# A change to a kernel

A Trainium2 kernel in raw Bass. Each change is traced through the code before it is run; then its result is given, and at the end why.

## The inputs

From the reference program:

~~~python
kernel_name = 'mk_xattn_ffn_d2_seqx_r8_1f18a5'
~~~

The reference program's inputs, by name, type and shape:

~~~text
x: float32 [8, 128, 128]
ctx_768: float32 [8, 128, 96]
L0_xattn_Wq: float32 [128, 128]
L0_xattn_bq: float32 [128]
L0_xattn_Wkv: float32 [256, 96]
L0_xattn_bkv: float32 [256]
L0_xattn_Wo: float32 [128, 128]
L0_xattn_bo: float32 [128]
L0_ffn_router_w: float32 [8, 128]
L0_ffn_expert_fc: float32 [8, 128, 512]
L0_ffn_expert_proj: float32 [8, 128, 512]
L1_xattn_Wq: float32 [128, 128]
L1_xattn_bq: float32 [128]
L1_xattn_Wk: float32 [96, 128]
L1_xattn_bk: float32 [128]
L1_xattn_Wv: float32 [96, 128]
L1_xattn_bv: float32 [128]
L1_xattn_Wo: float32 [128, 128]
L1_xattn_bo: float32 [128]
L1_ffn_Wg: float32 [128, 8]
L1_ffn_bg: float32 [8]
L1_ffn_W1: float32 [8, 128, 256]
L1_ffn_b1: float32 [8, 256]
L1_ffn_W2: float32 [8, 256, 128]
L1_ffn_b2: float32 [8, 128]
~~~

## The kernel

This version passes the check below. Parts that the changes do not touch are left out, as marked.

~~~python
import concourse.bass as bass
from concourse import mybir
from contextlib import ExitStack
import math
B, L, D = 8, 128, 128
M, DC = 128, 96
H, DH = 16, 8
E = 8
F0, F1 = 4 * D, 2 * D
N = B * L
P = 128
C0, C1 = F0 // P, F1 // P
HB = B // 2
HT = (N // 2 + E * (P - 1)) // P
TILES = 2 * HT
XS_PARTS = [(0, 2), (2, 6), (6, HT)]
SCALE = float(DH) ** -0.5
CLAMP = 10000.0 / SCALE
TEMP = 5.0
LAG = 5
VLAG = LAG + 1
STEPS = 2 * B + LAG + 3
PTR = 8
TRR = 4
FLOOR = 2.0 ** -96
FLOOR_SHIFT = -CLAMP + 96 * math.log(2.0) / SCALE
GATE_EPS = 1e-9
LN_EPS = 1e-5
A_COLS = dict(wk=512, wv=128, bk=4, bv=1, bq=4, wq=512)
R_COLS = dict(wo0=128, bo0=128, rw=8, wk=512, wv=128, wq=512, bq=4, bk=4, bv=1, wo1=128, bo1=128,
              wg=8, bg=8)
A_FIRST = 512 + 128 + 4 + 1
def columns(sizes):
    at, out = 0, {}
    for name, n in sizes.items():
        out[name] = (at, at + n)
        at += n
    return out, at
A_AT, A_N = columns(A_COLS)
R_AT, R_N = columns(R_COLS)
def build(nc, x_in, ctx_in, wa_in, wr_in, fc_in, proj_in, w1_in, w2_in, b2_in, out):
    fp32, bf16, i32 = mybir.dt.float32, mybir.dt.bfloat16, mybir.dt.int32
    ALU, ACT, AX = mybir.AluOpType, mybir.ActivationFunctionType, mybir.AxisListType.X
    AXY = mybir.AxisListType.XY
    slots_x = [nc.dram_tensor(f"slots_x{h}", (HT * P, D), fp32, kind="Internal").ap() for h in range(2)]
    slots_y = [nc.dram_tensor(f"slots_y{h}", (HT * P, D), fp32, kind="Internal").ap() for h in range(2)]
    ctx = ExitStack()
    with ctx:
        def sb(name, shape, dt=fp32):
            return ctx.enter_context(nc.sbuf_tensor(name, shape, dt))
        def sem(name):
            return ctx.enter_context(nc.semaphore(name))
# ... lines 53 to 55 left out
        before = sb("before", [P, P], bf16)
# ... lines 57 to 70 left out
        b2 = sb("b2", [E, D])
        def wcol(layer, name):
            if layer == 0 and name in A_AT:
                lo, hi = A_AT[name]
                return wa[:, lo:hi]
            lo, hi = R_AT[name + str(layer) if name in ("wo", "bo") else name]
            return wr[:, lo:hi]
        xr = sb("xr", [P, B, D])
# ... lines 79 to 82 left out
        vaug = sb("vaug", [P, B, H, 32])
# ... lines 84 to 87 left out
        PT = sb("PT", [P, PTR, 512])
# ... lines 89 to 91 left out
        OT = sb("OT", [P, B, L])
# ... lines 93 to 133 left out
        ps = ctx.enter_context(nc.psum_tensor("ps", [P, 8, 512], fp32))
# ... lines 135 to 143 left out
        k_ps, k_sb, v_ps, v_sb, q_ps, q_sb = (sem(n) for n in ("k_ps", "k_sb", "v_ps", "v_sb", "q_ps", "q_sb"))
        guard_in, guard_cnt, guard_tot, nan_known, ot_guarded = (
            sem(n) for n in ("guard_in", "guard_cnt", "guard_tot", "nan_known", "ot_guarded"))
        s_ps, s_top, top_clip, m_ps, m_sb = (sem(n) for n in ("s_ps", "s_top", "top_clip", "m_ps", "m_sb"))
# ... lines 148 to 157 left out
        up_ps, hT_rdy, dn_ps, x_exp = (sem(n) for n in ("up_ps", "hT_rdy", "dn_ps", "x_exp"))
        s_out = sem("s_out")
        xs_in = [[sem(f"xs_in{h}_{i}") for i in range(len(XS_PARTS))] for h in range(2)]
        b_done = sem("b_done")
        y_out = [sem(f"y_out{i}") for i in range(2)]
        gathered = [sem(f"gathered{b}") for b in range(B)]
        CONSTS = 6
        SB = lambda l, j: 4 * B * l + j + 1
        BB = lambda l, b: l * B + b + 1
        y_bank = lambda half: (4 * B + half) % 3
        K_BANK = [[0, 1, 2, 3, 4, 5, 6, 3], [4, 5, 6, 7, 4, 5, 6, 7]]
        Q_BANK = [[5, 6, 7, 3, 6, 3, 5, 4], [2, 6, 7, 1]]
        V_BANK = [[5, 4], [6, 7]]
        LN_BANK = [[4, 4], [0, 2], [1, None], [4, 5]]
        ROUTE = 1
        H_BANK, XT_BANK, Y_BANK = (3, 4), 5, 0
        RING = [{}, {}]
        for layer in range(2):
            for n in range(STEPS):
                m = n - LAG
                if layer == 1 and n == 8:
                    for i in range(4, 8):
                        RING[1]["q", i] = len(RING[1])
                if 0 <= m < 2 * B:
                    RING[layer]["st", 2 * m] = len(RING[layer])
# ... lines 183 to 189 left out
        XT_NO = lambda k, half: 2 * k + half + 1 - (k == 3)
        block = ctx.enter_context(nc.Block())
        @block.sync
        def _(sp):
# ... lines 194 to 208 left out
            def shift_rows(layer):
                for b in range(B):
                    sp.wait_ge(m_sb, BB(layer, b))
                    for k in range(4):
                        sp.dma_start(q4[DH:P:32, k, L * b:L * b + L],
                                     mT[4 * k:4 * k + 4, b % TRR, :]).then_inc(t_row[b % TRR], 16)
            shift_rows(0)
            def slots_in(h):
                sp.wait_ge(scattered[h], 16 * HB)
                for i, (lo, hi) in enumerate(XS_PARTS):
                    sp.dma_start(xs[:, HT * h + lo:HT * h + hi, :],
                                 slots_x[h].rearrange("(t p) d -> p t d", p=P)[:, lo:hi, :]).then_inc(xs_in[h][i], 16)
# ... lines 221 to 231 left out
            for half in range(2):
                sp.wait_ge(x_exp, 2 * (E - 1) + half + 1)
                sp.dma_start(out.rearrange("(b t) d -> t b d", t=L)[:, 4 * half:4 * half + 4, :],
                             xr[:, 4 * half:4 * half + 4, :]).then_inc(s_out, 16)
            sp.wait_ge(s_out, 32)
        @block.gpsimd
        def _(pool):
            count = [0]
            def link(ins):
                count[0] += 1
                ins.then_inc(pool_chain, 1)
                pool.wait_ge(pool_chain, count[0])
# ... lines 244 to 258 left out
            def rsqrt(k, half):
                pool.wait_ge(ln_var, 2 * k + half + 1)
                sl = slice(4 * half, 4 * half + 4)
                nc.gpsimd.tensor_tensor(rstd[:, sl], ve[:, sl], minus_half[:, sl], ALU.pow).then_inc(ln_rstd, 1)
            def add_bo(layer, half):
                pool.wait_ge(s_wr, 16)
                pool.wait_ge(ln_norm, 4 * layer + half + 1)
                sl = slice(4 * half, 4 * half + 4)
                nc.gpsimd.tensor_tensor(xr[:, sl, :], xr[:, sl, :],
                                        wcol(layer, "bo").unsqueeze(1).to_broadcast([P, 4, D]),
                                        ALU.add).then_inc(bo_added, 1)
# ... lines 270 to 274 left out
            def scatter(h):
                pool.wait_ge(slot_rdy, h + 1)
                pool.wait_ge(ln_norm, 3 + h)
                for b in range(HB * h, HB * h + HB):
                    pool.indirect_dma_start(slots_x[h], bass.IndirectOffsetOnAxis(slot_i[:, b:b + 1], 0),
                                            xn[:, b, :], None).then_inc(scattered[h], 16)
            def gather(h):
                pool.wait_ge(y_out[0], 16 * ((HT * (h + 1) + 1) // 2))
                pool.wait_ge(y_out[1], 16 * (HT * (h + 1) // 2))
                for b in range(HB * h, HB * h + HB):
                    pool.indirect_dma_start(yg[:, b, :], None, slots_y[h],
                                            bass.IndirectOffsetOnAxis(slot_i[:, b:b + 1], 0)).then_inc(gathered[b], 16)
# ... lines 287 to 305 left out
        def _(act):
            act.dma_start(xr[:], x_in.rearrange("(b t) d -> t b d", t=L)).then_inc(s_x, 16)
            count = [0]
            def link(ins):
                count[0] += 1
                ins.then_inc(act_chain, 1)
                act.wait_ge(act_chain, count[0])
            def ln_evac(k, half):
                act.wait_ge(ln_tr, 2 * k + half + 1)
                if k == 1 and half == 0:
                    act.wait_ge(q_ps, 8)
                if k == 2:
                    act.wait_ge(lg_ps, half + 1)
                if k == 3 and half == 0:
                    act.wait_ge(q_ps, 16)
                nc.scalar.activation(xT[:, 512 * half:512 * half + 512], ps[:, LN_BANK[k][half], :],
                                     ACT.Copy).then_inc(ln_xT, 1)
            def ln_evac_ring():
                act.wait_ge(ln_tr, 6)
                act.wait_ge(lg_ps, 2)
                nc.scalar.activation(xT[:, 512:1024], ps[:, ring_at(1, "ln"), :], ACT.Copy).then_inc(b_done, 1)
            def keys_evac(layer, i):
                act.wait_ge(k_ps, 8 * layer + i + 1)
                half, k = divmod(i, 4)
                nc.scalar.activation(k4[:, k, 512 * half:512 * half + 512], ps[:, K_BANK[layer][i], :], ACT.Identity,
                                     bias=bk4[:, layer, k:k + 1],
                                     accum_out=qk_sums[:, i:i + 1] if layer else None).then_inc(k_sb, 1)
            def queries_evac(layer, i):
                act.wait_ge(q_ps, 8 * layer + i + 1)
                half, k = divmod(i, 4)
                nc.scalar.activation(q4[:, k, 512 * half:512 * half + 512], ps[:, Q_BANK[layer][i], :], ACT.Identity,
                                     bias=wcol(layer, "bq")[:, k:k + 1],
                                     accum_out=qk_sums[:, 8 + i:9 + i] if layer else None).then_inc(q_sb, 1)
            def queries_evac_ring(i):
                act.wait_ge(q_ps, 8 + i + 1)
                nc.scalar.activation(q4[:, i % 4, 512:1024], ps[:, ring_at(1, ("q", i)), :], ACT.Identity,
                                     bias=wcol(1, "bq")[:, i % 4:i % 4 + 1],
                                     accum_out=qk_sums[:, 8 + i:9 + i]).then_inc(b_done, 1)
            def guard_evac():
                act.wait_ge(guard_tot, 1)
                nc.scalar.activation(gsb[:], ps[:, ring_at(1, "guard"), 0:B + 1], ACT.Copy).then_inc(b_done, 1)
            def attention(layer):
                def exp(j):
                    act.wait_ge(st_ps, SB(layer, j))
                    if SB(layer, j) > PTR:
                        act.wait_ge(o_ps, SB(layer, j) - PTR)
                    nc.scalar.activation(PT[:, j % PTR, :], ps[:, ring_at(layer, ("st", j)), :], ACT.Exp,
                                         scale=SCALE).then_inc(b_done, 1)
                def top_evac(b):
                    act.wait_ge(m_ps, BB(layer, b))
                    if BB(layer, b) > TRR:
                        act.wait_ge(t_row[b % TRR], 64 * ((BB(layer, b) - 1) // TRR))
                    nc.scalar.activation(mT[:, b % TRR, :], ps[0:H, 7, 384:512], ACT.Copy).then_inc(m_sb, 1)
                def o_evac(b):
                    act.wait_ge(o_ps, SB(layer, 4 * b + 3))
                    if layer * B + b >= 2:
                        act.wait_ge(t_ps, layer * B + b - 1)
                    nc.scalar.activation(osb[:, b % 2, :], ps[:, 6, 0:256], ACT.Copy).then_inc(o_sb, 1)
                for n in range(STEPS):
                    m = n - LAG
                    if layer == 1 and n == 8:
                        for i in range(4, 8):
                            queries_evac_ring(i)
                    if 0 <= m < 2 * B:
                        exp(2 * m)
                    if n % 2 == 0 and 2 <= n <= 2 * B:
                        top_evac(n // 2 - 1)
                    if 0 <= m < 2 * B:
                        exp(2 * m + 1)
                    if layer == 0 and n < 2:
                        keys_evac(0, 4 + 2 * n)
                        keys_evac(0, 5 + 2 * n)
                    if layer == 0 and n == 2:
                        ln_evac(0, 1)
                    if layer == 0 and n in (3, 4):
                        queries_evac(0, 2 * n - 2)
                        queries_evac(0, 2 * n - 1)
                    if layer == 1 and n == 7:
                        ln_evac_ring()
                    if layer == 1 and n == 10:
                        guard_evac()
                    b, last = divmod(n - VLAG, 2)
                    if last and 0 <= b < B:
                        o_evac(b)
                    if layer == 0 and n == 18:
                        ln_evac(1, 0)
            act.wait_ge(s_wa, 16)
            act.wait_ge(dve_const, 1)
            for i in range(4):
                keys_evac(0, i)
            ln_evac(0, 0)
            for i in range(4):
                queries_evac(0, i)
            attention(0)
            def fc_copy(t):
                expert = act.value_load(eid[0:1, t:t + 1], min_val=0, max_val=E - 1)
                if t >= 2:
                    act.wait_ge(h_ps, t - 1)
                nc.scalar.activation(fcb[:, t % 2, :], fc[:, bass.ds(expert, 1), :].rearrange("p a f -> p (a f)"),
                                     ACT.Copy).then_inc(fc_rdy, 1)
            for i in range(6):
                keys_evac(1, i)
            ln_evac(1, 1)
            keys_evac(1, 6)
            keys_evac(1, 7)
            act.wait_ge(eid_rdy, 1)
            act.wait_ge(s_fc, 32)
            fc_copy(0)
            fc_copy(1)
            for t in range(TILES):
                act.wait_ge(h_ps, t + 1)
                if t >= 2:
                    act.wait_ge(h_sq, t - 1)
                nc.scalar.activation(hr[:, t % 2, :], ps[:, H_BANK[t % 2], :], ACT.Relu).then_inc(h_relu, 1)
                if t + 2 == HT:
                    act.wait_ge(eid_rdy, 2)
# ... lines 422 to 436 left out
            def gates_evac():
                act.wait_ge(gT_ps, 1)
                nc.scalar.activation(gT[:].rearrange("p b l -> p (b l)"), ps[0:E, 6:8, :].rearrange("p a n -> p (a n)"),
                                     ACT.Copy).then_inc(gT_sb, 1)
            for e in range(E):
                act.wait_ge(s_w12[e % 2], 32 * (e // 2 + 1))
# ... lines 443 to 452 left out
        def _(dve):
            count = [0]
            def link(ins):
                count[0] += 1
                ins.then_inc(dve_chain, 1)
                dve.wait_ge(dve_chain, count[0])
            def ln_stats(k, half):
                bs = range(4 * half, 4 * half + 4)
                sl = slice(4 * half, 4 * half + 4)
                for b in bs:
                    ins = nc.vector.bn_stats(stats[:, b, :], xr[:, b, :])
                link(ins)
                for b in bs:
                    ins = nc.vector.bn_aggr(mv[:, b, :], stats[:, b, :])
                link(ins)
                nc.vector.tensor_scalar(ve[:, sl], mv[:, sl, 1], LN_EPS, None, ALU.add).then_inc(ln_var, 1)
            def ln_normalise(k, half):
                dve.wait_ge(ln_rstd, 2 * k + half + 1)
                if k == 2:
                    dve.wait_ge(scattered[half], 16 * HB)
                if k in (1, 3):
                    dve.wait_ge(ln_tr, 2 * k - 1 + half)
                for b in range(4 * half, 4 * half + 4):
                    ins = nc.vector.tensor_scalar(xn[:, b, :], xr[:, b, :], mv[:, b, 0:1], rstd[:, b:b + 1],
                                                  ALU.subtract, ALU.mult)
                ins.then_inc(ln_norm, 1)
            def v_evac(layer, half):
                dve.wait_ge(v_ps, 2 * layer + half + 1)
                src = ps[:, V_BANK[layer][half], :].rearrange("p (q g x) -> p q g x", g=4, x=16)
                dst = vaug[:].rearrange("p b (c j g) x -> p (b c) j g x", c=2, j=2)
                for j in range(2):
                    ins = nc.vector.tensor_copy(dst[:, 8 * half:8 * half + 8, j, :, 8 * j:8 * j + 8],
                                                src[:, :, :, 8 * j:8 * j + 8])
                ins.then_inc(v_sb, 1)
            def attention(layer):
                def tops(j):
                    dve.wait_ge(s_ps, SB(layer, j))
                    b, g = divmod(j, 4)
                    nc.vector.tensor_reduce(mx[:, b, g:H:4], ps[:, j % 3, :].rearrange("p (k m) -> p k m", m=M),
                                            axis=AX, op=ALU.max).then_inc(s_top, 1)
                def clip_tops(b):
                    dve.wait_ge(s_top, SB(layer, 4 * b + 3))
                    link(nc.vector.tensor_scalar(mx[:, b, :], mx[:, b, :], -CLAMP, CLAMP, ALU.max, ALU.min))
                    nc.vector.tensor_scalar(mx[:, b, :], mx[:, b, :], FLOOR_SHIFT, None, ALU.max).then_inc(top_clip, 1)
                def norm(b):
                    dve.wait_ge(t_ps, BB(layer, b))
                    t = ps[:, 7, 0:256].rearrange("p (q x) -> p q x", x=32)
                    link(nc.vector.reciprocal(rc[:, b % 2, :].rearrange("p (q j) -> p q j", j=2), t[:, :, 16:18]))
                    if layer * B + b >= 2:
                        dve.wait_ge(a_ps, layer * B + b - 1)
                    nc.vector.tensor_tensor(
                        att[:, b % 2, :].rearrange("p (q j d) -> p q j d", j=2, d=DH),
                        t[:, :, 0:16].rearrange("p q (j d) -> p q j d", d=DH),
                        rc[:, b % 2, :].rearrange("p (q j) -> p q j", j=2).unsqueeze(3).to_broadcast([P, 8, 2, DH]),
                        ALU.mult).then_inc(att_sb, 1)
                def ot(b):
                    dve.wait_ge(a_ps, BB(layer, b))
                    ins = nc.vector.tensor_scalar(OT[:, b, :], ps[:, 7, 256:384], wcol(layer, "bv"), None, ALU.add)
                    ins.then_inc(ot_sb, 1)
                def guarded(half):
                    dve.wait_ge(ot_sb, BB(1, 4 * half + 3))
                    sl = slice(4 * half, 4 * half + 4)
                    nc.vector.copy_predicated(OT[:, sl, :], nan_any[:, 0:1].unsqueeze(2).to_broadcast([P, 4, L]),
                                              vmean[:, sl].unsqueeze(2).to_broadcast([P, 4, L])).then_inc(ot_guarded, 1)
                def add_and_stats(half):
                    dve.wait_ge(y_ps, 2 * layer + half + 1)
                    dve.wait_ge(bo_added, 2 * layer + half + 1)
                    sl = slice(4 * half, 4 * half + 4)
                    link(nc.vector.tensor_tensor(xr[:, sl, :], ps[:, y_bank(half), :].rearrange("p (b d) -> p b d", b=4),
                                                 xr[:, sl, :], ALU.add))
                    ln_stats(2 * layer + 1, half)
                for n in range(STEPS):
                    if n < 2 * B:
                        tops(2 * n)
                        tops(2 * n + 1)
                    if layer == 0 and n in (2, 3):
                        v_evac(0, n - 2)
                    if layer == 1 and n == 4:
                        moe_add(1)
                        ln_stats(2, 1)
                    if layer == 1 and n == 6:
                        ln_normalise(2, 1)
                    if layer == 1 and n == 9:
                        guard_count()
                    if layer == 1 and n == 11:
                        guard_means()
                    b, odd = divmod(n, 2)
                    if layer == 1 and odd and b < B:
                        clip_tops(b)
                    if n == 16:
                        add_and_stats(0)
                    if layer == 0 and n == 18:
                        ln_normalise(1, 0)
                    if not odd and VLAG + 2 <= n <= VLAG + 2 * B:
                        norm((n - VLAG - 2) // 2)
                    if odd and VLAG + 3 <= n <= VLAG + 1 + 2 * B:
                        ot((n - VLAG - 3) // 2)
                    if layer == 1 and n in (15, 23):
                        guarded(n // 16)
                    if layer == 0 and n == 20:
                        choose(0)
                    if layer == 0 and n == 21:
                        place(0)
                if layer == 1:
                    ln_normalise(3, 0)
                add_and_stats(1)
                ln_normalise(2 * layer + 1, 1)
            def guard_count():
                dve.wait_ge(b_done, ring_no(1, ("q", 7)))
                link(nc.vector.tensor_tensor(tn2[:], qk_sums[:], qk_sums[:], ALU.not_equal))
                nc.vector.tensor_reduce(nan_rows[:], tn2[:], axis=AX, op=ALU.add).then_inc(guard_cnt, 1)
            def guard_means():
                dve.wait_ge(b_done, ring_no(1, "guard"))
                nc.vector.tensor_scalar(vmean[:], gsb[:, 0:B], 1.0 / M, wcol(1, "bv"), ALU.mult, ALU.add).then_inc(nan_known, 1)
                nc.vector.tensor_scalar(nan_any[:], gsb[:, B:B + 1], 0.5, None, ALU.is_gt).then_inc(nan_known, 1)
                dve.wait_ge(nan_known, 2)
            def moe_add(half):
                for b in range(HB * half, HB * half + HB):
                    dve.wait_ge(gathered[b], 16)
                    ins = nc.vector.tensor_tensor(xr[:, b, :], xr[:, b, :], yg[:, b, :], ALU.add)
                link(ins)
            def first_max(src, top, onehot, bs=slice(0, B)):
                n = bs.stop - bs.start
                link(nc.vector.tensor_reduce(top[:, bs], src[:, bs, :], axis=AX, op=ALU.max))
                link(nc.vector.tensor_tensor(eq[:, bs, :], src[:, bs, :], top[:, bs].unsqueeze(2).to_broadcast([P, n, E]), ALU.is_equal))
                link(nc.vector.tensor_tensor(eq[:, bs, :], eq[:, bs, :], rank_down[:].unsqueeze(1).to_broadcast([P, n, E]), ALU.mult))
                link(nc.vector.tensor_reduce(lgm[:, bs], eq[:, bs, :], axis=AX, op=ALU.max))
                return nc.vector.tensor_tensor(onehot[:, bs, :], eq[:, bs, :], lgm[:, bs].unsqueeze(2).to_broadcast([P, n, E]), ALU.is_equal)
            def choose(h):
                bs = slice(HB * h, HB * h + HB)
                dve.wait_ge(lg_ps, h + 1)
                link(nc.vector.tensor_copy(lg[:, bs, :], ps[:, ROUTE, 0:E * HB].rearrange("p (b e) -> p b e", e=E)))
                first_max(lg, m1, oh, bs).then_inc(oh_rdy, 1)
            def place(h):
                bs = slice(HB * h, HB * h + HB)
                dve.wait_ge(cum_ps, h + 1)
                link(nc.vector.tensor_scalar(tiles_i[:, h, :], ps[:, ROUTE, 96:104], float(P - 1), None, ALU.add))
                link(nc.vector.tensor_scalar(tiles_i[:, h, :], tiles_i[:, h, :], 7, None, ALU.logical_shift_right))
                link(nc.vector.tensor_copy(tiles_f[:, h, :], tiles_i[:, h, :]))
                link(nc.vector.tensor_tensor(upsel[:, h], upto[:], tiles_f[:, h, :].unsqueeze(1).to_broadcast([P, E, E]), ALU.mult))
                link(nc.vector.tensor_reduce(ends[:, h, :], upsel[:, h], axis=AX, op=ALU.add))
                link(nc.vector.tensor_tensor(base[:, h, :], ends[:, h, :], tiles_f[:, h, :], ALU.subtract))
                link(nc.vector.tensor_scalar(base[:, h, :], base[:, h, :], float(P), None, ALU.mult))
                link(nc.vector.tensor_tensor(oh2[:, bs, :], ps[:, ROUTE, 64:96].rearrange("p (b e) -> p b e", e=E),
                                             base[:, h, :].unsqueeze(1).to_broadcast([P, HB, E]), ALU.add))
                link(nc.vector.tensor_tensor(oh2[:, bs, :], oh2[:, bs, :], oh[:, bs, :], ALU.mult))
                link(nc.vector.tensor_reduce(slot_f[:, bs], oh2[:, bs, :], axis=AX, op=ALU.add))
                nc.vector.tensor_copy(slot_i[:, bs], slot_f[:, bs]).then_inc(slot_rdy, 1)
                link(nc.vector.tensor_tensor(cmp[:, h], ends[:, h, :].unsqueeze(1).to_broadcast([P, HT, E]),
                                             tile_no[:].unsqueeze(2).to_broadcast([P, HT, E]), ALU.is_le))
                ts = slice(HT * h, HT * h + HT)
                link(nc.vector.tensor_reduce(eid_f[:, ts], cmp[:, h], axis=AX, op=ALU.add))
                nc.vector.tensor_scalar(eid[:, ts], eid_f[:, ts], float(E - 1), None, ALU.min).then_inc(eid_rdy, 1)
            link(nc.vector.memset(vaug[:], 0.0))
            va = vaug[:].rearrange("p b (c j g) x -> p (b c) j g x", c=2, j=2)
            for j in range(2):
                nc.vector.memset(va[:, :, j, :, 16 + j:17 + j], 1.0)
            dve.wait_ge(pool_const, 1)
            link(nc.vector.tensor_reduce(shift_row[:], ident[:, DH:P:32], axis=AX, op=ALU.add))
            dve.wait_ge(s_wa, 16)
            nc.vector.tensor_scalar(bk4[:, 0, :], wcol(0, "bk"), shift_row[:, 0:1], None, ALU.subtract).then_inc(dve_const, 1)
            dve.wait_ge(s_x, 16)
            ln_stats(0, 0)
# ... lines 616 to 622 left out
            dve.wait_ge(s_wr, 16)
            nc.vector.tensor_scalar(bk4[:, 1, :], wcol(1, "bk"), shift_row[:, 0:1], None, ALU.subtract).then_inc(dve_const, 1)
            attention(0)
            choose(1)
            def xsT_evac(t):
                dve.wait_ge(xsT_ps, t + 1)
                if t >= 2:
                    dve.wait_ge(h_ps, t - 1)
                nc.vector.tensor_copy(xsT[:, t % 2, :], ps[:, XT_BANK, 0:P]).then_inc(xsT_sb, 1)
            def y_evac(t):
                dve.wait_ge(yt_ps, t + 1)
                if t >= 2:
                    dve.wait_ge(y_out[t % 2], 16 * (t // 2))
                nc.vector.tensor_copy(ys[:, t % 2, :], ps[:, Y_BANK, 0:D]).then_inc(yt_sb, 1)
            xsT_evac(0)
            for t in range(TILES):
                if t + 1 < TILES:
                    xsT_evac(t + 1)
                dve.wait_ge(h_relu, t + 1)
                if t >= 2:
                    dve.wait_ge(yt_ps, t - 1)
                nc.vector.tensor_tensor(h2[:, t % 2, :], hr[:, t % 2, :], hr[:, t % 2, :], ALU.mult).then_inc(h_sq, 1)
                if t >= 1:
                    y_evac(t - 1)
                if t == 0:
                    place(1)
                if t in (1, 2):
                    v_evac(1, t - 1)
                if t == 15:
                    moe_add(0)
                    ln_stats(2, 0)
                if t == 17:
                    ln_normalise(2, 0)
            y_evac(TILES - 1)
            attention(1)
            dve.wait_ge(lg1_ps, 1)
            link(nc.vector.tensor_tensor(lg[:], ps[:, 6, 0:64].rearrange("p (b e) -> p b e", e=E),
                                         wcol(1, "bg").unsqueeze(1).to_broadcast([P, B, E]), ALU.add))
            link(nc.vector.tensor_reduce(m1[:], lg[:], axis=AX, op=ALU.max))
            nc.vector.tensor_tensor(lg[:], lg[:], m1[:].unsqueeze(2).to_broadcast([P, B, E]), ALU.subtract).then_inc(lg1_sub, 1)
# ... lines 663 to 694 left out
        def _(pe):
            mm = nc.tensor.matmul
            def k_proj(layer, i):
                half, k = divmod(i, 4)
                mm(ps[:, K_BANK[layer][i], :], wcol(layer, "wk")[0:DC, P * k:P * k + P],
                   ctxT[:, 512 * half:512 * half + 512], start=True, stop=True).then_inc(k_ps, 1)
            def v_proj(layer, half):
                for i in range(4):
                    b = 4 * half + i
                    ins = mm(ps[:, V_BANK[layer][half], 128 * i:128 * i + 128], ctxT[:, M * b:M * b + M],
                             wcol(layer, "wv")[0:DC, :], start=True, stop=True)
                ins.then_inc(v_ps, 1)
            def ln_transpose(k, half):
                pe.wait_ge(ln_norm, 2 * k + half + 1)
                for i in range(4):
                    ins = nc.tensor.transpose(ps[:, LN_BANK[k][half], 128 * i:128 * i + 128], xn[:, 4 * half + i, :], ident[:])
                ins.then_inc(ln_tr, 1)
            def q_proj(layer, i):
                half, k = divmod(i, 4)
                if k == 0:
                    pe.wait_ge(ln_xT, 4 * layer + half + 1)
                mm(ps[:, Q_BANK[layer][i], :], wcol(layer, "wq")[:, P * k:P * k + P], xT[:, 512 * half:512 * half + 512],
                   start=True, stop=True).then_inc(q_ps, 1)
            def second_half(layer, n):
                if layer == 0 and n == 0:
                    pe.wait_ge(ln_xT, 1)
                    k_proj(0, 4)
                    pe.wait_ge(q_sb, 1)
                    k_proj(0, 5)
                if layer == 0 and n == 1:
                    pe.wait_ge(q_sb, 2)
                    k_proj(0, 6)
                    pe.wait_ge(q_sb, 4)
                    k_proj(0, 7)
                if layer == 0 and n == 2:
                    pe.wait_ge(k_sb, 5)
                    ln_transpose(0, 1)
                    pe.wait_ge(k_sb, 6)
                    v_proj(0, 0)
                if layer == 0 and n == 3:
                    pe.wait_ge(k_sb, 7)
                    q_proj(0, 4)
                    pe.wait_ge(k_sb, 8)
                    q_proj(0, 5)
                    v_proj(0, 1)
                if layer == 0 and n == 4:
                    pe.wait_ge(v_sb, 1)
                    q_proj(0, 6)
                    pe.wait_ge(v_sb, 2)
                    q_proj(0, 7)
                if layer == 1 and n == 7:
                    pe.wait_ge(b_done, ring_no(1, "ln") - 3)
                    pe.wait_ge(ln_norm, 6)
                    for i in range(4):
                        ins = nc.tensor.transpose(ps[:, ring_at(1, "ln"), 128 * i:128 * i + 128], xn[:, 4 + i, :], ident[:])
                    ins.then_inc(ln_tr, 1)
            def second_queries():
                pe.wait_ge(b_done, ring_no(1, "ln"))
                for i in range(4, 8):
                    pe.wait_ge(b_done, ring_no(1, ("q", i)) - 3)
                    mm(ps[:, ring_at(1, ("q", i)), :], wcol(1, "wq")[:, P * (i - 4):P * (i - 4) + P], xT[:, 512:1024],
                       start=True, stop=True).then_inc(q_ps, 1)
            def attention(layer):
                def scores(n):
                    b, u = divmod(n, 2)
                    if u == 0 and b % 4 == 0:
                        pe.wait_ge(k_sb, 8 * layer + b + 4)
                        if layer == 1 and b == 4:
                            pe.wait_ge(b_done, ring_no(1, ("q", 7)))
                        else:
                            pe.wait_ge(q_sb, 8 * layer + b + 4)
                    if n >= 1:
                        pe.wait_ge(s_top, SB(layer, 2 * n - 2))
                def scores_t(m):
                    b, u = divmod(m, 2)
                    if m == 0 and layer == 0:
                        pe.wait_ge(q_sb, 8)
                    if u == 0:
                        pe.wait_ge(t_row[b % TRR], 64 * ((BB(layer, b) - 1) // TRR + 1))
                    if ring_no(layer, ("st", 2 * m + 1)) > 3:
                        pe.wait_ge(b_done, ring_no(layer, ("st", 2 * m + 1)) - 3)
                def score(n, i, k):
                    b, u = divmod(n, 2)
                    r = 32 * (2 * u + i)
                    ins = mm(ps[:, (2 * n + i) % 3, P * k:P * k + P], q4[r:r + 32, k, L * b:L * b + L],
                             k4[r:r + 32, k, M * b:M * b + M], start=True, stop=True, tile_position=(r, 0))
                    if k == 3:
                        ins.then_inc(s_ps, 1)
                def score_t(m, i, k):
                    b, u = divmod(m, 2)
                    r = 32 * (2 * u + i)
                    ins = mm(ps[:, ring_at(layer, ("st", 2 * m + i)), P * k:P * k + P], k4[r:r + 32, k, M * b:M * b + M],
                             q4[r:r + 32, k, L * b:L * b + L], start=True, stop=True, tile_position=(r, 0))
                    if k == 3:
                        ins.then_inc(st_ps, 1)
                def top_transpose(b):
                    if layer == 0:
                        pe.wait_ge(s_top, SB(layer, 4 * b + 3))
                    else:
                        pe.wait_ge(top_clip, b + 1)
                    at = b - 4
                    if b == 0:
                        pe.wait_ge(q_sb, 8 * layer + 3)
                    if at >= 0:
                        pe.wait_ge(ot_sb, BB(layer, at))
# ... lines 800 to 802 left out
                def values(j):
                    b, g = divmod(j, 4)
                    c, first = g // 2, g % 2 == 0
                    if layer == 0:
                        pe.wait_ge(b_done, ring_no(0, ("st", j)))
                    else:
                        pe.wait_ge(p_clamp, j + 1)
                    if g == 0:
                        if b % 4 == 0:
                            pe.wait_ge(v_sb, 2 * layer + b // 4 + 1)
                        if b > 0:
                            pe.wait_ge(o_sb, BB(layer, b - 1))
                    for k in range(4):
                        ins = mm(ps[32 * k:32 * k + 32, 6, 128 * c:128 * c + 128], vaug[:, b, 4 * g + k, :],
                                 PT[:, j % PTR, 128 * k:128 * k + 128], start=first, stop=not first,
                                 tile_position=(0, 32 * k))
                    ins.then_inc(o_ps, 1)
                def o_transpose(b):
                    pe.wait_ge(o_sb, BB(layer, b))
                    if b + 4 <= B:
                        pe.wait_ge(m_sb, BB(layer, b + 3))
                    if b > 0:
                        pe.wait_ge(ot_sb, BB(layer, b - 1))
                    for c in range(2):
                        ins = nc.tensor.transpose(ps[:, 7, 128 * c:128 * c + 128], osb[:, b % 2, 128 * c:128 * c + 128], ident[:])
                    ins.then_inc(t_ps, 1)
                def a_transpose(b):
                    pe.wait_ge(att_sb, BB(layer, b))
                    nc.tensor.transpose(ps[:, 7, 256:384], att[:, b % 2, :], ident[:]).then_inc(a_ps, 1)
                def out_proj(half):
                    pe.wait_ge(s_wr, 16)
                    pe.wait_ge(s_top, SB(layer, 4 * B - 3 + half))
                    if layer == 0:
                        pe.wait_ge(ot_sb, BB(0, 4 * half + 3))
                    else:
                        pe.wait_ge(ot_guarded, half + 1)
                    for i in range(4):
                        ins = mm(ps[:, y_bank(half), 128 * i:128 * i + 128], OT[:, 4 * half + i, :], wcol(layer, "wo"),
                                 start=True, stop=True)
                    ins.then_inc(y_ps, 1)
                for n in range(STEPS):
                    m = n - LAG
                    if layer == 1 and n == 8:
                        second_queries()
                    if n < 2 * B:
                        scores(n)
                    if 0 <= m < 2 * B:
# ... lines 850 to 857 left out
                    if layer == 1 and n == 10:
# ... lines 859 to 861 left out
                        mm(ps[:, ring_at(1, "guard"), 0:B], wcol(1, "wv")[0:DC, :], ctxsum[:], start=True, stop=True)
                        mm(ps[:, ring_at(1, "guard"), B:B + 1], ones[:], nan_rows[:], start=True, stop=True).then_inc(guard_tot, 1)
                    odd = n % 2
                    if odd and VLAG + 3 <= n <= VLAG + 1 + 2 * B:
                        a_transpose((n - VLAG - 3) // 2)
                    if not odd and 2 <= n <= 2 * B:
                        top_transpose(n // 2 - 1)
                    second_half(layer, n)
                    if n == 16:
                        out_proj(0)
                    if 0 <= n - VLAG < 2 * B:
                        values(2 * (n - VLAG))
                        values(2 * (n - VLAG) + 1)
                    if not odd and VLAG + 2 <= n <= VLAG + 2 * B:
                        o_transpose((n - VLAG - 2) // 2)
                    if layer == 0 and n == 18:
                        ln_transpose(1, 0)
                    if layer == 0 and n == 19:
                        router(0)
                    if layer == 0 and n == 21:
                        ranks(0)
                out_proj(1)
            def router(h):
                pe.wait_ge(ln_xT, 3 + h)
                if h == 1:
                    pe.wait_ge(eid_rdy, 1)
                for i in range(HB):
                    b = HB * h + i
                    ins = mm(ps[:, ROUTE, E * i:E * i + E], xT[:, L * b:L * b + L], wcol(0, "rw"), start=True, stop=True)
                ins.then_inc(lg_ps, 1)
            def ranks(h):
                pe.wait_ge(oh_rdy, h + 1)
                mine = oh[:, HB * h:HB * h + HB, :]
                mm(ps[:, ROUTE, 64:96], before[:], mine.rearrange("p b e -> p (b e)"), start=True, stop=False)
                for b in range(HB - 1):
                    mm(ps[:, ROUTE, 64 + E * (b + 1):96].rearrange("p (b e) -> p b e", e=E), ones_bf[:],
                       mine[:, b:b + 1, :].to_broadcast([P, HB - 1 - b, E]), start=False, stop=(b == HB - 2))
                for b in range(HB):
                    ins = mm(ps[:, ROUTE, 96:104], ones_bf[:], mine[:, b, :], start=(b == 0), stop=(b == HB - 1))
                ins.then_inc(cum_ps, 1)
            pe.wait_ge(s_ctx, 16)
            pe.wait_ge(s_wa, 16)
            for i in range(4):
                k_proj(0, i)
            pe.wait_ge(pool_const, CONSTS)
            ln_transpose(0, 0)
            pe.wait_ge(s_wq, 16)
            for i in range(3):
                q_proj(0, i)
            pe.wait_ge(k_sb, 4)
            q_proj(0, 3)
            attention(0)
            for i in range(6):
                if i >= 4:
                    pe.wait_ge(k_sb, 8 + i - 3)
                k_proj(1, i)
            ln_transpose(1, 1)
            for i in range(6, 8):
                pe.wait_ge(k_sb, 8 + i - 3)
                k_proj(1, i)
            router(1)
            for half in range(2):
                pe.wait_ge(k_sb, 8 + 7 + half)
                v_proj(1, half)
            def xs_transpose(t):
                for i, (lo, _) in enumerate(XS_PARTS):
                    if t % HT == lo:
                        pe.wait_ge(xs_in[t // HT][i], 16)
                if t >= 1:
                    pe.wait_ge(xsT_sb, t)
                nc.tensor.transpose(ps[:, XT_BANK, 0:P], xs[:, t, :], ident[:]).then_inc(xsT_ps, 1)
            def up(t):
                pe.wait_ge(xsT_sb, t + 1)
                pe.wait_ge(fc_rdy, t + 1)
                if t >= 2:
                    pe.wait_ge(h_relu, t - 1)
                for c in range(C0):
                    ins = mm(ps[:, H_BANK[t % 2], P * c:P * c + P], fcb[:, t % 2, P * c:P * c + P], xsT[:, t % 2, :],
                             start=True, stop=True)
                ins.then_inc(h_ps, 1)
# ... lines 942 to 953 left out
            for t in range(TILES):
# ... lines 955 to 958 left out
                up(t)
                if t == HT:
                    pe.wait_ge(eid_rdy, 2)
                if t >= 1:
                    down(t - 1)
                if t == 18:
                    ln_transpose(2, 0)
                if t == 19:
                    q_proj(1, 0)
                    pe.wait_ge(v_sb, 4)
                    q_proj(1, 1)
                if t == 20:
                    q_proj(1, 2)
                    q_proj(1, 3)
            down(TILES - 1)
            pe.wait_ge(yt_sb, TILES)
            attention(1)
            ln_transpose(3, 0)
            ln_transpose(3, 1)
            for b in range(B):
                if b % 4 == 0:
                    pe.wait_ge(ln_xT, XT_NO(3, b // 4))
                ins = mm(ps[:, 6, E * b:E * b + E], xT[:, L * b:L * b + L], wcol(1, "wg"), start=True, stop=True)
            ins.then_inc(lg1_ps, 1)
            def expert_up(e, half):
                if half == 0:
                    pe.wait_ge(s_w12[e % 2], 32 * (e // 2 + 1))
                if e > 0:
                    pe.wait_ge(hT_rdy, (2 * (e - 1) + half + 1) * C1)
                for c in range(C1):
                    mm(ps[:, 2 * half + c, :], w1[:, e % 2, P * c:P * c + P], xT[:, 512 * half:512 * half + 512],
                       start=True, stop=True).then_inc(up_ps, 1)
            def expert_down(e, half):
                pe.wait_ge(hT_rdy, (2 * e + half + 1) * C1)
                if e > 0:
                    pe.wait_ge(x_exp, 2 * (e - 1) + half + 1)
                for i in range(4):
                    for c in range(C1):
                        ins = mm(ps[:, 4 + half, P * i:P * i + P], hT[:, half, c, P * i:P * i + P], w2[:, e % 2, c, :],
                                 start=(c == 0), stop=(c == C1 - 1))
                ins.then_inc(dn_ps, 1)
            def gates_transpose():
                pe.wait_ge(gates_rdy, 1)
                for b in range(B):
                    ins = nc.tensor.transpose(ps[0:E, 6 + b // 4, L * (b % 4):L * (b % 4) + L], gates[:, b, :], ident[:])
                ins.then_inc(gT_ps, 1)
            def gated_b2():
                pe.wait_ge(gT_sb, 1)
                pe.wait_ge(s_b2, 16)
                for b in range(B):
                    ins = mm(ps[:, 6 + b // 4, D * (b % 4):D * (b % 4) + D], gT[:, b, :], b2[:], start=True, stop=True)
                ins.then_inc(b2_ps, 1)
# ... lines 1011 to 1021 left out
_OUT = (8, 128, 128)
def kernel(**inputs):
# ... lines 1024 to 1026 left out
    def get(name):
        return np.asarray(inputs[name])
    def rows(a):
        out = np.zeros((P, a.shape[1]), a.dtype)
        out[:a.shape[0]] = a
        return out
    def spaced(a):
        out = np.zeros((a.shape[0], 4, 4, 32), a.dtype)
        out[..., 0:DH] = a.reshape(a.shape[0], 4, 4, DH)
        return out.reshape(a.shape[0], 512)
    def bias4(a):
        out = np.zeros((4, 32, 4), a.dtype)
        out[:, 0:DH, :] = a.reshape(4, 4, DH).transpose(1, 2, 0)
        return out.reshape(P, 4)
    def spread(a):
        return np.broadcast_to(a[None, :], (P, a.shape[0]))
# ... lines 1043 to 1067 left out
    for name, a in arrays.items():
        in_map["in_" + name] = np.ascontiguousarray(a)
        args.append(nc.dram_tensor("in_" + name, in_map["in_" + name].shape, mybir.dt.from_np(in_map["in_" + name].dtype), kind="ExternalInput").ap())
    out = nc.dram_tensor("out", (N, D), mybir.dt.float32, kind="ExternalOutput").ap()
# ... lines 1072 to 1075 left out
~~~

## The check

Each version is built for the chip and then run in the instruction-level simulator with its race detector on. The run must end, and the outputs must be finite and agree with the reference within bounds. A version can fail by a data race, a semaphore race, a deadlock, NaN or inf, wrong values, a read of memory that it has not written, or a refusal by the build. The simulator fills memory that was never written with NaN and refuses most reads of bytes that still belong to an earlier tile.

## Change 1, to the kernel above

~~~diff
--- before.py
+++ after.py
@@ -164,13 +164,13 @@
         CONSTS = 6
         SB = lambda l, j: 4 * B * l + j + 1
         BB = lambda l, b: l * B + b + 1
-        y_bank = lambda half: (4 * B + half) % 3
-        K_BANK = [[0, 1, 2, 3, 4, 5, 6, 3], [4, 5, 6, 7, 4, 5, 6, 7]]
-        Q_BANK = [[5, 6, 7, 3, 6, 3, 5, 4], [2, 6, 7, 1]]
-        V_BANK = [[5, 4], [6, 7]]
-        LN_BANK = [[4, 4], [0, 2], [1, None], [4, 5]]
-        ROUTE = 1
-        H_BANK, XT_BANK, Y_BANK = (3, 4), 5, 0
+        y_bank = lambda layer, half: (2, 1 - layer)[half]
+        K_BANK = [[0, 1, 2, 3, 4, 5, 6, 3], [0, 2, 1, 2, 3, 4, 5, 6]]
+        Q_BANK = [[5, 6, 7, 3, 6, 3, 5, 4], [2, 6, 7, 0]]
+        V_BANK = [[5, 4], [3, 4]]
+        LN_BANK = [[4, 4], [1, 2], [0, None], [4, 5]]
+        ROUTE = 0
+        H_BANK, XT_BANK, Y_BANK = (3, 4), 5, 1
         RING = [{}, {}]
         for layer in range(2):
             for n in range(STEPS):
@@ -330,6 +330,14 @@
                 nc.scalar.activation(k4[:, k, 512 * half:512 * half + 512], ps[:, K_BANK[layer][i], :], ACT.Identity,
                                      bias=bk4[:, layer, k:k + 1],
                                      accum_out=qk_sums[:, i:i + 1] if layer else None).then_inc(k_sb, 1)
+            def values_evac(half):
+                act.wait_ge(v_ps, 2 + half + 1)
+                src = ps[:, V_BANK[1][half], :].rearrange("p (q g x) -> p q g x", g=4, x=16)
+                dst = vaug[:].rearrange("p b (c j g) x -> p (b c) j g x", c=2, j=2)
+                for j in range(2):
+                    ins = nc.scalar.activation(dst[:, 8 * half:8 * half + 8, j, :, 8 * j:8 * j + 8],
+                                               src[:, :, :, 8 * j:8 * j + 8], ACT.Copy)
+                ins.then_inc(v_sb, 1)
             def queries_evac(layer, i):
                 act.wait_ge(q_ps, 8 * layer + i + 1)
                 half, k = divmod(i, 4)
@@ -389,6 +397,15 @@
                         o_evac(b)
                     if layer == 0 and n == 18:
                         ln_evac(1, 0)
+                    if layer == 0 and n == 17:
+                        keys_evac(1, 0)
+                    if layer == 0 and 19 <= n <= 21:
+                        keys_evac(1, n - 18)
+                    if layer == 1 and n < 2:
+                        keys_evac(1, 4 + 2 * n)
+                        keys_evac(1, 5 + 2 * n)
+                    if layer == 1 and n in (2, 3):
+                        values_evac(n - 2)
             act.wait_ge(s_wa, 16)
             act.wait_ge(dve_const, 1)
             for i in range(4):
@@ -403,11 +420,7 @@
                     act.wait_ge(h_ps, t - 1)
                 nc.scalar.activation(fcb[:, t % 2, :], fc[:, bass.ds(expert, 1), :].rearrange("p a f -> p (a f)"),
                                      ACT.Copy).then_inc(fc_rdy, 1)
-            for i in range(6):
-                keys_evac(1, i)
             ln_evac(1, 1)
-            keys_evac(1, 6)
-            keys_evac(1, 7)
             act.wait_ge(eid_rdy, 1)
             act.wait_ge(s_fc, 32)
             fc_copy(0)
@@ -476,9 +489,9 @@
                     ins = nc.vector.tensor_scalar(xn[:, b, :], xr[:, b, :], mv[:, b, 0:1], rstd[:, b:b + 1],
                                                   ALU.subtract, ALU.mult)
                 ins.then_inc(ln_norm, 1)
-            def v_evac(layer, half):
-                dve.wait_ge(v_ps, 2 * layer + half + 1)
-                src = ps[:, V_BANK[layer][half], :].rearrange("p (q g x) -> p q g x", g=4, x=16)
+            def v_evac(half):
+                dve.wait_ge(v_ps, half + 1)
+                src = ps[:, V_BANK[0][half], :].rearrange("p (q g x) -> p q g x", g=4, x=16)
                 dst = vaug[:].rearrange("p b (c j g) x -> p (b c) j g x", c=2, j=2)
                 for j in range(2):
                     ins = nc.vector.tensor_copy(dst[:, 8 * half:8 * half + 8, j, :, 8 * j:8 * j + 8],
@@ -518,7 +531,7 @@
                     dve.wait_ge(y_ps, 2 * layer + half + 1)
                     dve.wait_ge(bo_added, 2 * layer + half + 1)
                     sl = slice(4 * half, 4 * half + 4)
-                    link(nc.vector.tensor_tensor(xr[:, sl, :], ps[:, y_bank(half), :].rearrange("p (b d) -> p b d", b=4),
+                    link(nc.vector.tensor_tensor(xr[:, sl, :], ps[:, y_bank(layer, half), :].rearrange("p (b d) -> p b d", b=4),
                                                  xr[:, sl, :], ALU.add))
                     ln_stats(2 * layer + 1, half)
                 for n in range(STEPS):
@@ -526,7 +539,7 @@
                         tops(2 * n)
                         tops(2 * n + 1)
                     if layer == 0 and n in (2, 3):
-                        v_evac(0, n - 2)
+                        v_evac(n - 2)
                     if layer == 1 and n == 4:
                         moe_add(1)
                         ln_stats(2, 1)
@@ -543,16 +556,18 @@
                         add_and_stats(0)
                     if layer == 0 and n == 18:
                         ln_normalise(1, 0)
+                    if layer == 0 and n == 20:
+                        choose(0)
                     if not odd and VLAG + 2 <= n <= VLAG + 2 * B:
                         norm((n - VLAG - 2) // 2)
                     if odd and VLAG + 3 <= n <= VLAG + 1 + 2 * B:
                         ot((n - VLAG - 3) // 2)
                     if layer == 1 and n in (15, 23):
                         guarded(n // 16)
-                    if layer == 0 and n == 20:
-                        choose(0)
                     if layer == 0 and n == 21:
                         place(0)
+                    if layer == 0 and n == 23:
+                        place_tiles(0)
                 if layer == 1:
                     ln_normalise(3, 0)
                 add_and_stats(1)
@@ -598,6 +613,7 @@
                 link(nc.vector.tensor_tensor(oh2[:, bs, :], oh2[:, bs, :], oh[:, bs, :], ALU.mult))
                 link(nc.vector.tensor_reduce(slot_f[:, bs], oh2[:, bs, :], axis=AX, op=ALU.add))
                 nc.vector.tensor_copy(slot_i[:, bs], slot_f[:, bs]).then_inc(slot_rdy, 1)
+            def place_tiles(h):
                 link(nc.vector.tensor_tensor(cmp[:, h], ends[:, h, :].unsqueeze(1).to_broadcast([P, HT, E]),
                                              tile_no[:].unsqueeze(2).to_broadcast([P, HT, E]), ALU.is_le))
                 ts = slice(HT * h, HT * h + HT)
@@ -646,8 +662,7 @@
                     y_evac(t - 1)
                 if t == 0:
                     place(1)
-                if t in (1, 2):
-                    v_evac(1, t - 1)
+                    place_tiles(1)
                 if t == 15:
                     moe_add(0)
                     ln_stats(2, 0)
@@ -742,6 +757,19 @@
                     q_proj(0, 6)
                     pe.wait_ge(v_sb, 2)
                     q_proj(0, 7)
+                if layer == 1 and n == 0:
+                    k_proj(1, 4)
+                    k_proj(1, 5)
+                if layer == 1 and n == 1:
+                    k_proj(1, 6)
+                    pe.wait_ge(q_sb, 10)
+                    k_proj(1, 7)
+                if layer == 1 and n == 2:
+                    pe.wait_ge(k_sb, 13)
+                    v_proj(1, 0)
+                if layer == 1 and n == 3:
+                    pe.wait_ge(k_sb, 14)
+                    v_proj(1, 1)
                 if layer == 1 and n == 7:
                     pe.wait_ge(b_done, ring_no(1, "ln") - 3)
                     pe.wait_ge(ln_norm, 6)
@@ -769,6 +797,8 @@
                     b, u = divmod(m, 2)
                     if m == 0 and layer == 0:
                         pe.wait_ge(q_sb, 8)
+                    if m == 0 and layer == 1:
+                        pe.wait_ge(v_sb, 4)
                     if u == 0:
                         pe.wait_ge(t_row[b % TRR], 64 * ((BB(layer, b) - 1) // TRR + 1))
                     if ring_no(layer, ("st", 2 * m + 1)) > 3:
@@ -834,10 +864,12 @@
                     pe.wait_ge(s_top, SB(layer, 4 * B - 3 + half))
                     if layer == 0:
                         pe.wait_ge(ot_sb, BB(0, 4 * half + 3))
+                    if half == 1:
+                        pe.wait_ge(k_sb, 11)
                     else:
                         pe.wait_ge(ot_guarded, half + 1)
                     for i in range(4):
-                        ins = mm(ps[:, y_bank(half), 128 * i:128 * i + 128], OT[:, 4 * half + i, :], wcol(layer, "wo"),
+                        ins = mm(ps[:, y_bank(layer, half), 128 * i:128 * i + 128], OT[:, 4 * half + i, :], wcol(layer, "wo"),
                                  start=True, stop=True)
                     ins.then_inc(y_ps, 1)
                 for n in range(STEPS):
@@ -874,15 +906,24 @@
                         values(2 * (n - VLAG) + 1)
                     if not odd and VLAG + 2 <= n <= VLAG + 2 * B:
                         o_transpose((n - VLAG - 2) // 2)
+                    if layer == 0 and n == 17:
+                        pe.wait_ge(s_top, SB(0, 4 * B - 1))
+                        k_proj(1, 0)
                     if layer == 0 and n == 18:
                         ln_transpose(1, 0)
+                        k_proj(1, 1)
                     if layer == 0 and n == 19:
                         router(0)
-                    if layer == 0 and n == 21:
+                        k_proj(1, 2)
+                    if layer == 0 and n == 20:
+                        pe.wait_ge(k_sb, 10)
+                        k_proj(1, 3)
                         ranks(0)
                 out_proj(1)
             def router(h):
                 pe.wait_ge(ln_xT, 3 + h)
+                if h == 0:
+                    pe.wait_ge(k_sb, 9)
                 if h == 1:
                     pe.wait_ge(eid_rdy, 1)
                 for i in range(HB):
@@ -911,18 +952,9 @@
             pe.wait_ge(k_sb, 4)
             q_proj(0, 3)
             attention(0)
-            for i in range(6):
-                if i >= 4:
-                    pe.wait_ge(k_sb, 8 + i - 3)
-                k_proj(1, i)
+            pe.wait_ge(k_sb, 12)
             ln_transpose(1, 1)
-            for i in range(6, 8):
-                pe.wait_ge(k_sb, 8 + i - 3)
-                k_proj(1, i)
             router(1)
-            for half in range(2):
-                pe.wait_ge(k_sb, 8 + 7 + half)
-                v_proj(1, half)
             def xs_transpose(t):
                 for i, (lo, _) in enumerate(XS_PARTS):
                     if t % HT == lo:
@@ -965,7 +997,6 @@
                     ln_transpose(2, 0)
                 if t == 19:
                     q_proj(1, 0)
-                    pe.wait_ge(v_sb, 4)
                     q_proj(1, 1)
                 if t == 20:
                     q_proj(1, 2)
~~~

### Trace

1. Hunks in order.
- Bank tables: `y_bank(layer, half)`; new `K_BANK[1]`, `Q_BANK[1]`, `V_BANK[1]`, `LN_BANK[1..2]`; `ROUTE` 1 to 0; `Y_BANK` 0 to 1.
- Scalar queue: new `values_evac` (reads `v_ps`, writes `vaug`, increments `v_sb`); `keys_evac(1, 0..3)` at layer 0 n = 17, 19, 20, 21; `keys_evac(1, 4..7)` at layer 1 n = 0, 1; `values_evac` at n = 2, 3; the old block after `attention(0)` removed.
- Vector queue: `v_evac` loses its layer argument; `y_bank` gains one; `choose(0)` moves before `norm`; `place` is split and `place_tiles(0)` runs at n = 23; `v_evac(1, ...)` leaves the tile loop.
- Tensor queue: layer 1 `k_proj` and `v_proj` move into `second_half`; `scores_t` waits on `v_sb`; `out_proj` gets `if half == 1: pe.wait_ge(k_sb, 11)`; `k_proj(1, 0..3)` at layer 0 n = 17 to 20; `ranks(0)` at 20; `router(0)` waits on `k_sb`; the old projections are removed; a `v_sb` wait is removed from the tile loop.

2. Banks first. `y_bank(0, 0)` is 2, `y_bank(0, 1)` is 1; `y_bank(1, 0)` is 2, `y_bank(1, 1)` is 0. Scores use `(2 * n + i) % 3`, so score j uses bank j % 3, j from 0 to 63. The last scores are j = 60 in bank 0, 61 in 1, 62 in 2, 63 in 0.
- Is bank 2 free for `out_proj(0)` at n = 16? Its wait is `s_top >= SB(layer, 4 * B - 3 + half)`. With 4B = 32, j runs from 0 to 31 per layer, which corrects the count above: n < 16, two per n, so the last are j = 29 in bank 2, 30 in 0, 31 in 1.
- Half 0 waits on `SB(0, 29)` = 30, so `tops(29)` has read bank 2. Half 1 waits on `SB(0, 30)` = 31, but bank 1 holds j = 31, and 31 increments do not cover it. The layer 0 sequence adds `pe.wait_ge(s_top, SB(0, 4 * B - 1))` = 32 at n = 17, ahead of `out_proj(1)` on the same in-order queue, so bank 1 is covered in layer 0. In layer 1, half 1 uses bank 0, which held j = 30, covered by its own wait. The bank choice holds.

3. `out_proj` now reads, in order:
`if layer == 0:` / `pe.wait_ge(ot_sb, BB(0, 4 * half + 3))`
`if half == 1:` / `pe.wait_ge(k_sb, 11)`
`else:` / `pe.wait_ge(ot_guarded, half + 1)`.
To which `if` does the `else` belong? The `else` is at the same indentation as `if half == 1:` and follows its body, so it pairs with that one. The earlier version paired it with `if layer == 0:`. Unrolled by hand:
- layer 0, half 0: `ot_sb >= 4`, then `ot_guarded >= 1`.
- layer 0, half 1: `ot_sb >= 8`, then `k_sb >= 11`.
- layer 1, half 0: `ot_guarded >= 1`.
- layer 1, half 1: `k_sb >= 11` only.

4. Can `ot_guarded >= 1` be met in layer 0? The only printed increment is in `guarded`: `nc.vector.copy_predicated(OT[:, sl, :], ...).then_inc(ot_guarded, 1)`. It is called from `if layer == 1 and n in (15, 23): guarded(n // 16)`, on the Vector queue, inside `attention(1)`. Before that call the Vector queue must finish `attention(0)`.
In `attention(0)` at n == 16 it calls `add_and_stats(0)`, whose first line is `dve.wait_ge(y_ps, 2 * layer + half + 1)` = 1. The first increment of `y_ps` is the last matmul of `out_proj(0)` in layer 0, `ins.then_inc(y_ps, 1)`, which stands behind the new wait on the tensor queue. So the tensor queue waits for `ot_guarded` from layer 1, and the Vector queue waits for `y_ps` from layer 0. Neither can move; the cycle closes.

5. Could another instruction raise `ot_guarded`? Its name occurs in the semaphore declaration, in `guarded` and in `out_proj` only. The left-out Vector lines 616 to 622 sit in the prologue of layer 0, and 663 to 694 follow `attention(1)`, so the latter come too late. Left-out lines 850 to 857 and 859 to 861 of `attention` on the tensor queue cannot help printed program order, since the wait precedes them or depends on n == 10 of layer 1. No printed line opens the cycle.

6. Where do the other queues stop? The tensor queue at n = 16 has issued `scores` up to n = 15 and the `scores_t` for m = 11, then `second_half` and `out_proj(0)`. The scalar queue reaches `exp` at n = 17 for m = 12 and needs `st_ps` = `SB(0, 24)` = 25; the tensor queue has produced 24, so it stops there. The Sync queue waits on later `m_sb` or the scatter, which needs `slot_rdy` from `place(0)` at n = 21. All depend on the two stuck queues.

7. Does a changed line produce a fault before n = 16 of layer 0? Layer 0 entries `K_BANK[0]`, `Q_BANK[0]`, `V_BANK[0]` and `LN_BANK[0]` are unaltered. `v_evac(half)` with `V_BANK[0]` and wait `half + 1` equals the old layer 0 form. `scores_t` adds its wait only for layer 1. `second_half` additions need layer 1. The first new instructions, `k_proj(1, 0)` and `keys_evac(1, 0)`, are at n = 17. Nothing changed is executed earlier than the `out_proj(0)` wait.

8. Remaining places, briefly.
- Layer 1, half 1 no longer waits on `ot_guarded >= 2`, so `out_proj(1)` reads `OT[:, 4..7, :]` while `guarded(1)` at n = 23 may be writing it; `k_sb >= 11` was met long before. This would be an unordered read and write, but the run must first leave layer 0.
- `k_sb >= 11` for layer 0, half 1: counts 8 from layer 0 plus `keys_evac(1, 0..2)` gives 11, issued on the scalar queue by n = 20, so it would be met, and it frees bank 1 from `K_BANK[1][2]`.
- `values_evac` reads PSUM and writes SBUF on the Scalar engine, which the Trainium skill's PSUM page allows. Its waits are `v_ps >= 3` and 4, raised by `v_proj(1, 0)` and `v_proj(1, 1)`, at n = 2 and 3.
- `place_tiles(0)` at n = 23 follows `place(0)` and reads `ends[:, 0, :]`, written there and followed by a `link` wait.
- `ranks(0)` at n = 20 waits on `oh_rdy >= 1` from `choose(0)` at Vector n = 20. `choose` needs `lg_ps >= 1` from `router(0)` at n = 19, so there is no backward edge there.

9. Weighing. The `else` of `out_proj` puts an `ot_guarded` wait on layer 0, half 0, which only layer 1 can satisfy, and layer 1 cannot start without it. This is certain on every schedule and is met at n = 16 of the first layer, before any other changed instruction runs. The missing guard in layer 1 ranks second and is never reached. The forecast is a hang.

Verdict before the run: it deadlocks (chance of passing: 2 in 100).

### Result

The version deadlocked.

~~~text
DeadlockException: Deadlock detected!
simulate(): machine quiescent with 22 timeline(s) still parked — deadlock:
  Core 0: DVE waits for PE, PE waits for DVE.
  Core 0: DVE is stuck at I-1446 (EventSemaphore, just before kernel.py:534): y_ps (Sem151) is 0 and must be >= 1. PE I-2666 (Matmult, kernel.py:872) would add 1, but comes 3 instructions after I-2663, where PE is stuck; 3 more instructions would add to it.
  Core 0: PE is stuck at I-2663 (Matmult, kernel.py:872): ot_guarded (Sem133) is 0 and must be >= 1. DVE I-1970 (CopyPredicated, kernel.py:528) would add 1, but comes 319 instructions after I-1446, where DVE is stuck; 1 more instruction would add to it.
  Core 0: SP is stuck at I-107 (DMACopy, kernel.py:219): scattered0 (Sem110) is 0 and must be >= 64. PL I-254 (DMACopy, kernel.py:279) would add 16, but comes 3 instructions after I-248, where PL is stuck; 3 more instructions would add to it.
  Core 0: ACT is stuck at I-525 (EventSemaphore, just before kernel.py:360): st_ps (Sem143) is 24 and must be >= 25. PE I-2691 (Matmult, kernel.py:816) 
~~~

## Trying a fix

Steps 3 and 4 found this: PE is stuck at `ot_guarded` 0 of 1, DVE at `y_ps` 0 of 1. Nesting the `k_sb` test under `if layer == 0:` returns `else` to layer 1, also restoring both guard waits, whose loss step 8 noted. The message is cut after ACT.

~~~diff
--- before.py
+++ after.py
@@ -865,6 +865,6 @@
                     if layer == 0:
                         pe.wait_ge(ot_sb, BB(0, 4 * half + 3))
-                    if half == 1:
-                        pe.wait_ge(k_sb, 11)
+                        if half == 1:
+                            pe.wait_ge(k_sb, 11)
                     else:
                         pe.wait_ge(ot_guarded, half + 1)
~~~

Layer 0, half 0 now waits only for `ot_sb`, so `y_ps` can rise; layer 1 waits for `ot_guarded` 1 and 2. `k_sb >= 11` is met by `keys_evac(1, 2)` at n = 20, before the last `out_proj(1)`. Layer 1, half 1 uses bank 0 and needs no such count. The remaining risk is a bank or ring fault past n = 16 that the hang hid; the printed waits for banks 0 to 6 appear to cover every reuse. Chance of passing: 88 in 100.

The patched version passed the check.

The run confirms that the program ends and passes; the patched version was not run on a chip. The patch cures the fault and gives up no part of the change; the one wait that it adds, `ot_guarded` >= 2 for layer 1, half 1, stood in the version before the change. The cause's "restoring both guard waits" is false: only layer 1, half 1 had lost one. The forecast's "waits only for `ot_sb`" leaves out the waits on `s_wr` and `s_top`, which `out_proj` makes first; both were already met when PE stood at `ot_guarded`. The forecast's "appear to cover every reuse" leaned on left-out ring definitions. No run tested the other bank waits alone.

## Why change 1 failed

Python pairs an `else` with the nearest `if` at its own indentation. Two in-order queues hang when each waits for an increment behind the other's wait. Both rules come from the code. Before the change, `else:` paired with `if layer == 0:`, so layer 0 never waited for the guard. A chip would hang too (not run): the Trainium skill's page on debugging hangs lists unsatisfiable semaphore waits as a cause.

The trace in hindsight. The forecast of a hang was right. Steps 3 and 4 decided it.

Step 5 says of the left-out tensor lines "the wait precedes them"; lines 850 to 857 stand before `out_proj(0)` within n = 16. The message settles the doubt: I-1970 and one more instruction add to `ot_guarded`.

Step 7 says "Nothing changed is executed earlier"; the rewritten `v_evac(n - 2)` runs at n = 2 and 3, though with the old layer 0 bank and waits.

Step 6 leaned on left-out lines for the `scores_t` calls; its 24 and 25 match the message.

The second fault in step 8, `OT` read beside `guarded(1)`, was not run; the patched version lacks it, since layer 1, half 1 waits for 2 again.

To carry over. When a new `if` is inserted between an `if` and its `else`, unroll every combination of the conditions. Check that no needed wait is lost, and that no wait's increment lies behind a wait that this same queue releases only later.
